# A change to a kernel

A Trainium2 kernel in raw Bass. Each change is traced through the code before it is run; then its result is given, and at the end why.

## The inputs

From the reference program:

~~~python
kernel_name = 'mk_gps_d2_gnn_r8_9a125d'
~~~

The reference program's inputs, by name, type and shape:

~~~text
x: float32 [384, 1024]
src: int32 [6144]
dst: int32 [6144]
edge_type_5: int32 [6144]
L0_gnn_edge_type_weights: float32 [4]
L0_gnn_wq: float32 [1024, 1024]
L0_gnn_bq: float32 [1024]
L0_gnn_wk: float32 [1024, 1024]
L0_gnn_bk: float32 [1024]
L0_gnn_wv: float32 [1024, 1024]
L0_gnn_bv: float32 [1024]
L0_gnn_wiq: float32 [1024, 1024]
L0_gnn_biq: float32 [1024]
L0_gnn_wik: float32 [1024, 1024]
L0_gnn_bik: float32 [1024]
L0_gnn_wiv: float32 [1024, 1024]
L0_gnn_biv: float32 [1024]
L0_gnn_wo: float32 [1024, 1024]
L0_gnn_bo: float32 [1024]
L0_mix_Wq: float32 [1024, 512]
L0_mix_Wk: float32 [1024, 512]
L0_mix_Wv: float32 [1024, 512]
L0_mix_Wo: float32 [512, 1024]
L0_mix_bo: float32 [1024]
L0_ffn_w1: float32 [512, 1024]
L0_ffn_b1: float32 [512]
L0_ffn_w2: float32 [1024, 512]
L0_ffn_b2: float32 [1024]
L1_gnn_W1: float32 [1024, 512]
L1_gnn_b1: float32 [512]
L1_gnn_Wg: float32 [4, 1024, 1]
L1_gnn_bg: float32 [4, 1]
L1_mix_Wq: float32 [1024, 1024]
L1_mix_bq: float32 [1024]
L1_mix_Wk: float32 [1024, 1024]
L1_mix_bk: float32 [1024]
L1_mix_Wv: float32 [1024, 1024]
L1_mix_bv: float32 [1024]
L1_mix_Wp: float32 [1024, 1024]
L1_mix_bp: float32 [1024]
L1_ffn_gate_W: float32 [1024, 8]
L1_ffn_W1: float32 [8, 1024, 256]
L1_ffn_b1: float32 [8, 256]
L1_ffn_W2: float32 [8, 256, 1024]
L1_ffn_b2: float32 [8, 1024]
~~~

## The kernel

This version passes the check below. Parts that the changes do not touch are left out, as marked.

~~~python
import concourse.bass as bass
from concourse import mybir
from contextlib import ExitStack
F32 = mybir.dt.float32
F32R = mybir.dt.float32r
BF16 = mybir.dt.bfloat16
F16 = mybir.dt.float16
I32 = mybir.dt.int32
U32 = mybir.dt.uint32
ALU = mybir.AluOpType
ACT = mybir.ActivationFunctionType
X = mybir.AxisListType.X
P = 128
N = 384
NT = N // P
D = 1024
KD = D // P
H0, DH = 16, 64
HID = 512
KH = HID // P
E = 6144
EC = E // P
NTYPE = 4
HOPS = 4
EXPERTS, EHID = 8, 256
HALF = 512
EPS = 1e-5
CLIP = 1e-5
ROUND = 12582912.0
NO_EDGE = -1.0e30
GROUPS = EC // 4
LATE = 5
RAW, RING, AHEAD = 3, 4, 3
ROWS = {}
_at = 0
for _n, _l in (("biv", D), ("bo", D), ("mix_bo", D), ("ffn_b1", HID), ("ffn_b2", D), ("gnn_b1", HID),
               ("wg0", D), ("bk", D), ("wg1", D), ("bv", D), ("wg2", D), ("bq", D), ("wg3", D), ("bp", D)):
    ROWS[_n] = (_at, _l)
    _at += _l
ROW_ORDER = list(ROWS)
ROW_SLOTS = 3
COLS = {"v1": 0, "q1": 8, "k1": 16, "q2": 24, "k2": 32, "e1": 40}
def schedule():
    steps, units = [], []
    def unit(name, i):
        steps.append(("unit", len(units), name, i))
        units.append((name, i))
    def run(name, a, b):
        for i in range(a, b):
            unit(name, i)
    steps.append(("transpose", "xn1"))
    for i in range(GROUPS):
        run("v1", i, i + 1) if i < KD else run("mk", i - KD, i - KD + 1)
        steps.append(("graph", i))
    run("v2", 0, 1)
    steps.append(("degree",))
    run("v2", 1, 2)
    steps.append(("norm",))
    run("v2", 2, 8)
    run("mv", 0, 4)
    run("mq", 0, 4)
# ... lines 62 to 143 left out
def evacuation_order(steps):
    steps = list(steps)
    for n in range(len(steps) - 1):
        if steps[n][0] == "scores" and steps[n][1] > 1 and steps[n + 1][0] == "unit":
            steps[n], steps[n + 1] = steps[n + 1], steps[n]
    return steps
STEPS, UNITS = schedule()
EVAC_STEPS = evacuation_order(STEPS)
UNIT_OF = {u: n for n, u in enumerate(UNITS)}
POOL_UNITS = {UNIT_OF[(name, i)] for name in ("k", "v", "q") for i in range(1, 8, 2)}
FEATURE_MAJOR = {"v1": "xn1", "mk": "xn1", "q1": "xn1", "k1": "xn1", "q2": "q1", "k2": "k1", "e1": "xn4"}
NODE_MAJOR = {"v2": ("v1", 4), "mv": ("xn1", 4), "mq": ("xn1", 4), "wo": ("o", 6), "g1": ("xn3", 4), "k": ("xn3", 4),
              "v": ("xn3", 4), "q": ("xn3", 4), "wp": ("y", 4), "e2": ("h", 8)}
STAGGERED = (("wo", 1), ("wp", 1), ("e2", 1))
def plan_banks():
    uses, fulls, where = [0] * 8, [0] * 8, {}
    def product(name, bank, unit=None):
        uses[bank] += 1
        if unit is None:
            fulls[bank] += 1
            where[name] = (bank, uses[bank], None, fulls[bank])
        else:
            where[name] = (bank, uses[bank], "unit", unit + 1)
# ... lines 167 to 259 left out
WHERE = plan_banks()
def sub_no(name, c, t):
    return {"mq": 0, "k": NT, "q": 3 * NT}[name] + NT * c + t + 1
def gps_kernel(nc, weights, x_in, edges, rows, cols, tiny, w1_in, w2_in, gate_in, eb2_in, out):
    with ExitStack() as ctx:
        def sem(name):
            return ctx.enter_context(nc.semaphore(name))
        base = (nc.sbuf_base + 63) // 64 * 64
        fence = ctx.enter_context(nc.sbuf_tensor("fence", [P, (nc.sbuf_usable_end - nc.sbuf_base) // 4 - 16], F32))
        del fence
        def at(name, shape, dt, kib):
            return nc.alloc_sbuf_tensor_at(name, shape, dt, offset=base + int(kib * 1024))
        XA, R0, R1, R2, R3, AT, MASK, CNT, RAWS, HIS, LOS, ROWS_AT, SMALL = (
            0, 12, 36, 60, 84.25, 108.25, 138.25, 142.75, 147.25, 159.25, 175.25, 191.25, 203.25)
        x_sb = at("x_sb", [P, NT, D], F32, XA)
        raw = at("raw", [P, RAW, D], F32, RAWS)
        w_hi = at("w_hi", [P, RING, D], F32R, HIS)
        w_lo = at("w_lo", [P, RING, D], F32R, LOS)
# ... lines 278 to 280 left out
        def pair(name, chunks, width, kib):
            return at(name, [P, 2, chunks, width], F32R, kib)
        TT = {"xn1": pair("xn1T", KD, N, R0), "v1": pair("v1T", KD, N, R1), "q1": pair("q1T", KD, N, R1),
# ... lines 284 to 307 left out
        v2 = at("v2", [P, 2, NT, D], F32R, R2)
# ... lines 309 to 319 left out
        base1 = at("base1", [P, NT, D], F32, R1)
        base2 = at("base2", [P, NT, D], F32, R1 + 12)
# ... lines 322 to 345 left out
        xn4 = at("xn4_nat", [P, NT, D], F32, R2)
# ... lines 347 to 389 left out
        bank = [ctx.enter_context(nc.psum_tensor(f"bank{b}", [P, 512], F32)) for b in range(8)]
        bank_full = [sem(f"bank_full{b}") for b in range(8)]
        bank_emptied = [sem(f"bank_emptied{b}") for b in range(8)]
        raw_landed = [sem(f"raw_landed{r}") for r in range(RAW)]
        hi_split = sem("hi_split")
        unit_split = sem("unit_split")
        pool_split = sem("pool_split")
        unit_done = sem("unit_done")
        act_hi = sem("act_hi")
        row_landed = [sem(f"row_landed{r}") for r in range(ROW_SLOTS)]
        x_landed = sem("x_landed")
        x_tile = [sem(f"x_tile{t}") for t in range(NT)]
        small_landed = sem("small_landed")
        edges_landed = sem("edges_landed")
        consts = sem("consts")
        onehots = sem("onehots")
        onehots_used = sem("onehots_used")
        key_ready = sem("key_ready")
# ... lines 408 to 419 left out
        k_twice = sem("k_twice")
        base1_ready, base2_ready = sem("base1_ready"), sem("base2_ready")
        ffn_landed = [sem(f"ffn_landed{w}") for w in range(2)]
        w_abs, w1_unit, w1_quant, w2_quant = (sem(n) for n in ("w_abs", "w1_unit", "w1_quant", "w2_quant"))
        sq_ready, rms_ready, quant_ready = sem("sq_ready"), sem("rms_ready"), sem("quant_ready")
        h_gelu = sem("h_gelu")
        aij_ready, msg_f, msg_ready = sem("aij_ready"), sem("msg_f"), sem("msg_ready")
        g_ready = sem("g_ready")
        base3_ready, base4_ready = sem("base3_ready"), sem("base4_ready")
# ... lines 429 to 434 left out
        v_chain, p_chain = sem("v_chain"), sem("p_chain")
        block = ctx.enter_context(nc.Block())
        def f(ap):
            return ap.bitcast(F32)
        def out_of(name):
            return bank[WHERE[name][0]]
        def wait_bank(pe, name):
            b, n, _, _ = WHERE[name]
            if n > 1:
                pe.wait_ge(bank_emptied[b], n - 1)
        def wait_full(eng, name):
            b, _, by, n = WHERE[name]
            eng.wait_ge(unit_done if by else bank_full[b], n)
        def full(ins, name):
            ins.then_inc(bank_full[WHERE[name][0]], 1)
        def wait_emptied(eng, name):
            b, n, _, _ = WHERE[name]
            eng.wait_ge(bank_emptied[b], n)
        def emptied(ins, name):
            ins.then_inc(bank_emptied[WHERE[name][0]], 1)
        def wait_unit(eng, name, i):
            eng.wait_ge(unit_done, UNIT_OF[(name, i)] + 1)
        def wait_split(eng, u):
            by_pool = u in POOL_UNITS
            eng.wait_ge(pool_split if by_pool else unit_split, sum((n in POOL_UNITS) == by_pool for n in range(u + 1)))
        def row_slot(name):
            i = ROW_ORDER.index(name)
            return i % ROW_SLOTS, 16 * (i // ROW_SLOTS + 1)
        def wait_row(eng, name):
            slot, n = row_slot(name)
            eng.wait_ge(row_landed[slot], n)
        def row(name, a=0, b=None):
            return row_sb[:, row_slot(name)[0], a:ROWS[name][1] if b is None else b]
        def bcast(ap, shape):
            return ap.unsqueeze(len(shape) - 1).to_broadcast(shape)
        def heads(ap):
            return ap.rearrange("p (h d) -> p h d", d=DH)
        @block.sync
        def _(sp):
            sp.dma_start(edge_i[:], edges).then_inc(edges_landed, 16)
            for t in range(NT):
                sp.dma_start(x_sb[:, t], x_in[t * P:(t + 1) * P, :]).then_inc(x_tile[t], 16)
            sp.dma_start(bias[:], cols).then_inc(small_landed, 16)
            sp.dma_start(tiny_sb[:], tiny.partition_broadcast(P)).then_inc(small_landed, 16)
            def load_row(name, free=None):
                if free:
                    free()
                o, n = ROWS[name]
                sp.dma_start(row(name), rows[o:o + n].partition_broadcast(P)).then_inc(row_landed[row_slot(name)[0]], 16)
            for s in STEPS:
                if s[0] == "unit":
                    _, u, name, i = s
                    if u >= RAW:
                        wait_split(sp, u - RAW)
                    sp.dma_start(raw[:, u % RAW, :], weights[u]).then_inc(raw_landed[u % RAW], 16)
                    if (name, i) == ("v1", 4):
                        for n in ROW_ORDER[:ROW_SLOTS]:
                            load_row(n)
                    if (name, i) == ("wo", 1):
                        wait_unit(sp, "q2", 7)
                        sp.dma_start(base1[:], x_in.rearrange("(t p) d -> p t d", p=P)).then_inc(x_landed, 16)
                        load_row("ffn_b1", lambda: wait_emptied(sp, "v2.1.2"))
                    if (name, i) == ("wo", 3):
                        wait_unit(sp, "k2", 7)
                        sp.dma_start(w2r[:], w2_in).then_inc(ffn_landed[1], 16)
                    if (name, i) == ("wo", 7):
                        wait_full(sp, "attend.15")
                        sp.dma_start(w1r[:], w1_in).then_inc(ffn_landed[0], 16)
                    if (name, i) == ("wo", 11):
                        load_row("ffn_b2", lambda: sp.wait_ge(base1_ready, NT))
                        load_row("gnn_b1")
                    if (name, i) == ("g1", 3):
                        load_row("wg0", lambda: wait_emptied(sp, "ffn_h.2"))
                        load_row("bk", lambda: sp.wait_ge(base2_ready, NT))
                    if (name, i) == ("k", 2):
                        load_row("wg1", lambda: wait_emptied(sp, "g1.0.2"))
                    if (name, i) == ("k", 6):
                        load_row("bv", lambda: sp.wait_ge(aij_ready, 1))
                    if (name, i) == ("v", 3):
                        load_row("wg2", lambda: wait_emptied(sp, "k.1.2"))
                    if (name, i) == ("v", 5):
                        load_row("bq", lambda: sp.wait_ge(aij_ready, 2))
                    if (name, i) == ("q", 2):
                        load_row("wg3", lambda: wait_emptied(sp, "v.1.2"))
                    if (name, i) == ("q", 4):
                        load_row("bp", lambda: sp.wait_ge(aij_ready, 3))
                    if (name, i) == ("wp", 3):
                        sp.wait_ge(base3_ready, NT)
                        sp.dma_start(gate[:], gate_in).then_inc(gate_landed, 16)
                        sp.wait_ge(eb2_zero, 1)
                        for j in range(3):
                            sp.dma_start(eb2[32 * j:32 * j + EXPERTS], eb2_in).then_inc(eb2_landed, 16)
            n = 0
            for c in range(2):
                for t in range(NT):
                    n += 1
                    sp.wait_ge(out_ready, n)
                    sp.dma_start(out[t * P:(t + 1) * P, c * HALF:(c + 1) * HALF],
                                 x_sb[:, t, c * HALF:(c + 1) * HALF]).then_inc(out_stored, 16)
            sp.wait_ge(out_stored, 16 * n)
        @block.gpsimd
        def _(pool):
            pn, pool_done = [0], set()
            def link(ins):
                pn[0] += 1
                ins.then_inc(p_chain, 1)
                pool.wait_ge(p_chain, pn[0])
            link(pool.memset(minus_round[:], -ROUND))
            pool.memset(minus_half[:], -0.5).then_inc(consts, 1)
# ... lines 544 to 555 left out
            pool.tensor_scalar(diag[:, 2 * P:3 * P], ident[:], 2.0 ** -96, None, ALU.mult).then_inc(consts, 1)
            def power(dst, src, scale, n):
                link(pool.tensor_scalar(dst, src, scale, EPS, ALU.mult, ALU.add))
                return pool.tensor_tensor(dst, dst, minus_half[:, 0:n], ALU.pow)
            def norm_power():
                for t in range(NT):
                    pool.wait_ge(ln_stats, NT * lns[0] + t + 1)
                    power(rstd[:, t:t + 1], mv[:, t, 1:2], 1.0, 1).then_inc(ln_rstd, 1)
                lns[0] += 1
            lns = [0]
            norm_power()
            for s in STEPS:
                if s[:2] in (("transpose", "xn3"), ("transpose", "xn4")):
                    norm_power()
                soft = s[0] == "unit" and (s[2], s[3]) in (("mq", 3), ("k", 3), ("k", 7), ("q", 3))
                for u in sorted(POOL_UNITS & {s[1] + AHEAD, s[1] + AHEAD + soft}) if s[0] == "unit" else ():
                    if u in pool_done:
                        continue
                    pool_done.add(u)
                    pool.wait_ge(hi_split, u + 1)
                    pool.tensor_tensor(w_lo[:, u % RING], raw[:, u % RAW], f(w_hi[:, u % RING]),
                                       ALU.subtract).then_inc(pool_split, 1)
                if s[0] == "hop_msg":
                    wait_emptied(pool, f"ai.{s[1]}")
                    pool.tensor_tensor(msg[:], msg[:], count[:], ALU.mult).then_inc(msg_f, 1)
                if s[0] == "unit" and s[2] == "k2":
                    wait_emptied(pool, f"k2.{s[3]}")
                    for r in range(2):
# ... lines 584 to 597 left out
                        ins = pool.tensor_tensor(mask[:], mask[:], picked[:, k % 2], ALU.add)
                        if k < NTYPE - 1:
                            link(ins)
                    ins.then_inc(mask_ready, 1)
                if s[0] == "attend" and s[1] == H0 - 1:
                    pool.wait_ge(x_landed, 16)
                    wait_row(pool, "bo")
                    wait_row(pool, "mix_bo")
                    link(pool.tensor_tensor(row("bo"), row("bo"), row("mix_bo"), ALU.add))
                    for t in range(NT):
                        pool.tensor_tensor(base1[:, t], base1[:, t], row("bo"), ALU.add).then_inc(base1_ready, 1)
                if s[0] == "ffn":
                    pool.wait_ge(power_ready, 1)
                    pool.tensor_tensor(power_out[:].rearrange("p a t -> p (a t)"), power_in[:].rearrange("p a t -> p (a t)"),
                                       minus_half[:], ALU.pow).then_inc(power_done, 1)
                    wait_row(pool, "ffn_b2")
                    for t in range(NT):
                        wait_emptied(pool, f"wo.0.{t}")
                        wait_emptied(pool, f"wo.1.{t}")
                        pool.tensor_tensor(base2[:, t], base1[:, t], row("ffn_b2"), ALU.add).then_inc(base2_ready, 1)
                    pool.wait_ge(sq_ready, NT)
                    power(q_s[:, 1], q_s[:, 0], 1.0 / HID, NT).then_inc(rms_ready, 1)
                if s[0] == "unit" and s[2:] == ("g1", 3):
                    for t in range(NT):
                        wait_emptied(pool, f"g1.0.{t}")
                        pool.tensor_tensor(x_sb[:, t, 0:HID], x_sb[:, t, 0:HID], g[:, t], ALU.add).then_inc(base4_ready, 1)
                if s == ("transpose_y", 0):
                    wait_row(pool, "bp")
                    pool.wait_ge(base4_ready, NT)
                    for t in range(NT):
                        pool.tensor_tensor(x_sb[:, t], x_sb[:, t], row("bp"), ALU.add).then_inc(p_chain, 1)
                        pn[0] += 1
                if s[0] == "hop_sum" and s[1] == HOPS - 1:
                    pool.wait_ge(p_chain, pn[0])
                    for t in range(NT):
                        wait_emptied(pool, f"hop.{HOPS - 1}.{t}")
                        pool.tensor_tensor(x_sb[:, t, HID:D], x_sb[:, t, HID:D], g[:, t], ALU.add).then_inc(base3_ready, 1)
                    wait_full(pool, f"hop.{HOPS - 1}.2")
                    pool.memset(eb2[:], 0.0).then_inc(eb2_zero, 1)
                if s[0] == "gate_weights":
                    pool.wait_ge(base3_ready, NT)
                    pool.memset(f(gate2[:]), 0.0).then_inc(gate_zero, 1)
                if s[0] == "gate":
                    pool.wait_ge(nat_ready, 3 * NT)
                    link(pool.iota(expert_i[:], pattern=[[1, EXPERTS]], base=0, channel_multiplier=0))
                    pool.tensor_copy(expert[:], expert_i[:]).then_inc(consts, 1)
                    for t in range(NT):
                        pool.tensor_tensor(x_sb[:, t], x_sb[:, t], xn4[:, t], ALU.add).then_inc(base4_ready, 1)
        @block.scalar
        def _(act):
            hi, split = [0], [0]
            def hi_part(dst, src, name=None, bias=0.0):
                if name:
                    wait_full(act, name)
                act.activation(dst, src, ACT.Identity, bias=bias).then_inc(act_hi, 1)
                hi[0] += 1
            def split_unit(u):
                act.wait_ge(raw_landed[u % RAW], 16 * (u // RAW + 1))
                if u >= RING:
                    act.wait_ge(unit_done, u - RING + 1)
                act.activation(w_hi[:, u % RING], raw[:, u % RAW], ACT.Copy).then_inc(hi_split, 1)
            def split_up_to(u):
                for n in range(split[0], min(u + 1, len(UNITS))):
                    split_unit(n)
                    split[0] = n + 1
            def chunk_hi(tname, k, name, col=None):
                b = 0.0 if col is None else bias[:, col:col + 1]
                hi_part(TT[tname][:, 0, k], out_of(name)[:, 0:N], name, b)
            def expert(i):
                wait_full(act, f"e1.{i}")
                if i >= 2:
                    act.wait_ge(h_scaled, 2 * (i - 2) + 2)
                emptied(act.activation(hf[:, i % 2], out_of(f"e1.{i}")[:, 0:N], ACT.Relu,
                                       bias=bias[:, COLS["e1"] + i:COLS["e1"] + i + 1]), f"e1.{i}")
                act.wait_ge(h_scaled, 2 * i + 1)
                hi_part(TT["h_a" if i < KD else "h_b"][:, 0, i % KD], hf[:, i % 2])
            def softmax(name, c):
                for t in range(NT):
                    dst = {"mq": mqn, "k": kf, "q": qf}[name]
                    dst = dst[:, t] if name == "mq" else dst[:, t, c * HALF:(c + 1) * HALF]
                    src = out_of(f"{name}.{c}.{t}")[:] if name == "mq" else dst
                    n = sub_no(name, c, t)
                    act.wait_ge(q_max, n)
# ... lines 681 to 689 left out
            for s in EVAC_STEPS:
# ... lines 691 to 710 left out
                if kind == "unit":
                    _, u, name, i = s
                    split_up_to(u + AHEAD)
                    if name in ("v1", "q1", "k1"):
                        if (name, i) == ("q1", 0):
                            wait_unit(act, "v2", 7)
                        if (name, i) == ("k1", 0):
                            wait_full(act, "mixo.3")
# ... lines 719 to 760 left out
                if kind == "gate_rows":
                    hi_part(cwT[:], out_of("cwT")[:, 0:N], "cwT")
                    act.wait_ge(eb2_landed, 48)
                    act.activation(eb2_parts[:], eb2[:], ACT.Copy).then_inc(eb2_hi, 1)
                    for e in range(EXPERTS):
                        wait_full(act, f"cw.{e}")
# ... lines 767 to 807 left out
                if kind == "ffn":
# ... lines 809 to 812 left out
                    for t in range(NT):
                        wait_emptied(act, f"ffn_h.{t}")
                        act.activation(hn[:, t], hn[:, t], ACT.Gelu).then_inc(h_gelu, 1)
                        act.wait_ge(h_gelu, t + 1)
                        if t:
                            act.wait_ge(sq_ready, t)
                        act.activation(junk[:, 0:HID], hn[:, t], ACT.Square, accum_out=q_s[:, 0, t:t + 1]).then_inc(sq_ready, 1)
                if kind == "hop_row":
                    n = s[1]
                    wait_full(act, f"ai.{n}")
                    act.wait_ge(aij_ready, n + 1)
                    for t in range(NT):
                        ins = act.activation(msg[:, t], out_of(f"ai.{n}")[:, 0:N], ACT.Tanh, bias=aij[:, 1, t:t + 1])
# ... lines 826 to 852 left out
                if kind == "gate_weights":
                    act.wait_ge(gate_landed, 16)
                    act.wait_ge(gate_zero, 1)
                    act.activation(gate2[:, 0, :, 0:EXPERTS], gate[:].rearrange("p (k e) -> p k e", e=EXPERTS),
                                   ACT.Copy).then_inc(gate_hi, 1)
                if kind == "gate_pick":
                    wait_emptied(act, "logits")
# ... lines 860 to 862 left out
        def _(dve):
            vn, hi, split, late = [0], [0], [0], []
            def link(ins):
                vn[0] += 1
                ins.then_inc(v_chain, 1)
                dve.wait_ge(v_chain, vn[0])
            def note(ins):
                vn[0] += 1
                ins.then_inc(v_chain, 1)
            def noted():
                dve.wait_ge(v_chain, vn[0])
            def lo_part(dst, src, hi_ap, name=None, col=None):
                hi[0] += 1
                dve.wait_ge(act_hi, hi[0])
                if col is None:
                    ins = dve.tensor_tensor(dst, src, f(hi_ap), ALU.subtract)
                else:
                    ins = dve.scalar_tensor_tensor(dst, src, bias[:, col:col + 1], f(hi_ap), ALU.add, ALU.subtract)
                if name:
                    emptied(ins, name)
                return ins
            def split_unit(u):
                if u in POOL_UNITS:
                    return
                dve.wait_ge(hi_split, u + 1)
                dve.tensor_tensor(w_lo[:, u % RING], raw[:, u % RAW], f(w_hi[:, u % RING]),
                                  ALU.subtract).then_inc(unit_split, 1)
            def split_up_to(u):
                for n in range(split[0], min(u + 1, len(UNITS))):
                    split_unit(n)
                    split[0] = n + 1
            def chunk_lo(tname, k, name, col=None):
                t = TT[tname]
                lo_part(t[:, 1, k], out_of(name)[:, 0:N], t[:, 0, k], name, col)
            lns = [0]
            def half_stats(src, t, c):
                note(dve.bn_stats(stats[:, t, c], src[:, t, c * HALF:(c + 1) * HALF]))
            def tile_stats(t):
                noted()
                dve.bn_aggr(mv[:, t], stats[:, t]).then_inc(ln_stats, 1)
                lns[0] += 1
            def layer_norm(src, dst, t):
                n = (lns[0] - 1) // NT * NT + t + 1
                dve.wait_ge(ln_rstd, n)
                dve.wait_ge(ln_stats, n)
                dve.tensor_scalar(dst[:, t], src[:, t], mv[:, t, 0:1], rstd[:, t:t + 1], ALU.subtract,
                                  ALU.mult).then_inc(nat_ready, 1)
            def softmax_heads(name, c, t):
# ... lines 911 to 922 left out
                dve.tensor_reduce(h8[:, n % 2], heads(src), X, ALU.max, negate=True).then_inc(q_max, 1)
            def softmax_heads_end(name, c, t, scale=None):
                tile = {"mq": mqn, "k": kf, "q": qf}[name]
                tile = tile[:, t] if name == "mq" else tile[:, t, c * HALF:(c + 1) * HALF]
# ... lines 927 to 937 left out
            def softmax(name, c):
                for t in range(NT + 1):
                    if t < NT:
                        softmax_heads(name, c, t)
                    if t:
                        softmax_heads_end(name, c, t - 1, 0.125 if name == "mq" else None)
                    if t == 1:
                        split_up_to(split[0])
            def hidden_quant():
# ... lines 947 to 954 left out
                for t in range(NT + 1):
                    if t < NT:
                        note(dve.tensor_scalar(hn[:, t], hn[:, t], q_s[:, 5, t:t + 1], ROUND, ALU.mult, ALU.add))
                    if t:
                        dve.wait_ge(v_chain, vn[0] - (t < NT))
                        dve.tensor_scalar(hq[:, t - 1], hn[:, t - 1], ROUND, None, ALU.subtract).then_inc(quant_ready, 1)
                quant_back(2)
                noted()
            def quant_rows(factor):
                link(dve.tensor_scalar(q_s[:, 3], q_s[:, 3], CLIP, None, ALU.max))
                link(dve.reciprocal(q_s[:, 4], q_s[:, 3]))
                link(dve.scalar_tensor_tensor(q_s[:, 5], q_s[:, 4], 127.0, factor, ALU.mult, ALU.mult))
            def quant_back(n):
                note(dve.tensor_scalar(q_s[:, 5 + n], q_s[:, 3], 1.0 / 127.0, w_s[:, 1, n - 1:n], ALU.mult, ALU.mult))
            def norm_quant():
# ... lines 970 to 986 left out
                for t in range(NT + 1):
                    if t < NT:
                        note(dve.tensor_scalar(xn2[:, t], base1[:, t], mv[:, t, 0:1], q_s[:, 5, t:t + 1], ALU.subtract, ALU.mult))
                    if t:
                        dve.wait_ge(v_chain, vn[0] - (t < NT))
                        dve.tensor_scalar(xq[:, t - 1], xn2[:, t - 1], ROUND, ROUND, ALU.add, ALU.subtract).then_inc(quant_ready, 1)
                quant_back(1)
                noted()
            def expert_split(i):
                e = i // 2
                tile = TT["h_a"] if i < KD else TT["h_b"]
                wait_emptied(dve, f"e1.{i}")
                wait_emptied(dve, f"cw.{e}")
                dve.tensor_tensor(hf[:, i % 2], hf[:, i % 2], cw_row[:, e], ALU.mult).then_inc(h_scaled, 1)
                dve.wait_ge(h_scaled, 2 * i + 1)
                hi[0] += 1
                dve.wait_ge(act_hi, hi[0])
                dve.tensor_tensor(tile[:, 1, i % KD], hf[:, i % 2], f(tile[:, 0, i % KD]), ALU.subtract).then_inc(h_scaled, 1)
            def dead_edges(q):
                pr = f"keys.{q}"
                wait_full(dve, pr)
                for j in range(4):
                    c = 4 * q + j
                    ins = dve.scalar_tensor_tensor(same[:, c % 2], out_of(pr)[:, j * P:(j + 1) * P], key[:, c:c + 1],
                                                   later[:], ALU.is_equal, ALU.mult, accum_out=dead[:, c:c + 1])
                    if j == 3:
                        emptied(ins, pr)
                        wait_emptied(dve, pr)
                    else:
                        link(ins)
# ... lines 1017 to 1052 left out
            for s in EVAC_STEPS:
# ... lines 1054 to 1096 left out
                if kind == "unit":
# ... lines 1098 to 1122 left out
                    if name in NODE_MAJOR and i % NODE_MAJOR[name][1] == NODE_MAJOR[name][1] - 1:
                        c = i // NODE_MAJOR[name][1]
                        sl = slice(c * HALF, (c + 1) * HALF)
                        if name in ("v2", "v"):
# ... lines 1127 to 1137 left out
                            for t in range(NT):
                                wait_emptied(dve, f"{name}.{c}.{t}")
                                if name == "v2":
                                    low, high, src = v2[:, 1, t, sl], v2[:, 0, t, sl], v2f[:, t, sl]
                                else:
                                    low, high = v_lo[:, t, 4 * c:4 * c + 4], v_hi[:, t, 4 * c:4 * c + 4, 0:P]
# ... lines 1144 to 1150 left out
                            if name == "k":
                                for t in range(NT):
                                    dve.wait_ge(q_ready, sub_no(name, c, t))
                                    lo_part(k2n[:, 1, t, sl], kf[:, t, sl], k2n[:, 0, t, sl]).then_inc(node_split, 1)
                        if name == "wo":
                            for t in range(NT):
                                dve.wait_ge(base1_ready, t + 1)
                                wait_full(dve, f"wo.{c}.{t}")
                                pr = f"wo.{c}.{t}"
                                emptied(dve.tensor_tensor_reduce(out=base1[:, t, sl], in0=out_of(pr)[:], in1=base1[:, t, sl],
                                                                 scale=1.0, scalar=-3.0e38, op0=ALU.add, op1=ALU.max,
                                                                 accum_out=span[:, 0, c, t:t + 1]), pr)
                                wait_emptied(dve, pr)
                                half_stats(base1, t, c)
                                note(dve.tensor_reduce(span[:, 1, c, t:t + 1], base1[:, t, sl], X, ALU.min))
                        if name == "g1":
                            wait_row(dve, "gnn_b1")
                            for t in range(NT):
                                wait_full(dve, f"g1.0.{t}")
                                emptied(dve.tensor_tensor(g[:, t], out_of(f"g1.0.{t}")[:], row("gnn_b1"), ALU.add), f"g1.0.{t}")
                            for t in range(NT):
                                wait_emptied(dve, f"g1.0.{t}")
                                lo_part(g2[:, 1, t], g[:, t], g2[:, 0, t]).then_inc(g_ready, 1)
                        if name == "wp":
                            for t in range(NT):
                                dve.wait_ge(base3_ready, t + 1)
                                wait_full(dve, f"wp.{c}.{t}")
                                emptied(dve.tensor_tensor(x_sb[:, t, sl], x_sb[:, t, sl], out_of(f"wp.{c}.{t}")[:], ALU.add),
                                        f"wp.{c}.{t}")
                                wait_emptied(dve, f"wp.{c}.{t}")
                                half_stats(x_sb, t, c)
                                if c == 1:
                                    tile_stats(t)
                                    if t:
                                        layer_norm(x_sb, xn4, t - 1)
                            if c == 1:
                                layer_norm(x_sb, xn4, NT - 1)
                                split_up_to(late.pop())
                        if name == "e2":
                            for t in range(NT):
                                dve.wait_ge(base4_ready, 2 * NT)
                                wait_full(dve, f"e2.{c}.{t}")
                                dve.tensor_tensor(x_sb[:, t, sl], x_sb[:, t, sl], out_of(f"e2.{c}.{t}")[:],
                                                  ALU.add).then_inc(out_ready, 1)
                    if name == "e1" and i >= LATE:
                        expert_split(i)
                if kind == "mix0_kT":
# ... lines 1198 to 1252 left out
                if kind == "ffn_mean":
# ... lines 1254 to 1262 left out
                    if w == 1:
                        link(ins)
                        dve.tensor_scalar(w2q[:].rearrange("p a b -> p (a b)"), w2r[:], ROUND, None, ALU.subtract).then_inc(w2_quant, 1)
                    else:
                        ins.then_inc(w1_unit, 1)
                if kind == "ffn":
                    norm_quant()
                    split_up_to(late.pop())
                    for k in range(KD // 2):
                        pr = f"xqT.{k}"
                        wait_full(dve, pr)
                        emptied(dve.tensor_scalar(xqT[:, 2 * k:2 * k + 2], out_of(pr)[:].bitcast(BF16)[:, 0:2 * N].rearrange(
                            "p (a n) -> p a n", a=2), 127.0, -128.0, ALU.min, ALU.max), pr)
                    wait_row(dve, "ffn_b1")
                    for t in range(NT):
                        wait_full(dve, f"ffn_h.{t}")
                        emptied(dve.scalar_tensor_tensor(hn[:, t], out_of(f"ffn_h.{t}")[:], q_s[:, 6, t:t + 1], row("ffn_b1"),
                                                         ALU.mult, ALU.add), f"ffn_h.{t}")
                    hidden_quant()
                    for k in range(KH // 2):
                        pr = f"hqT.{k}"
                        wait_full(dve, pr)
                        emptied(dve.tensor_scalar(hqT[:, 2 * k:2 * k + 2], out_of(pr)[:].bitcast(BF16)[:, 0:2 * N].rearrange(
                            "p (a n) -> p a n", a=2), 127.0, -128.0, ALU.min, ALU.max), pr)
                    for t in range(NT):
                        dve.wait_ge(base2_ready, t + 1)
                        for c in range(2):
                            pr = f"ffn_o.{t}.{c}"
                            sl = slice(c * HALF, (c + 1) * HALF)
                            wait_full(dve, pr)
                            emptied(dve.scalar_tensor_tensor(x_sb[:, t, sl], out_of(pr)[:], q_s[:, 7, t:t + 1], base2[:, t, sl],
                                                             ALU.mult, ALU.add), pr)
                            wait_emptied(dve, pr)
                            half_stats(x_sb, t, c)
                        tile_stats(t)
                        if t:
                            layer_norm(x_sb, xn3, t - 1)
                    layer_norm(x_sb, xn3, NT - 1)
                if kind == "hop_dot":
                    n = s[1]
# ... lines 1303 to 1305 left out
                    for t in range(NT):
                        for j in range(2):
                            dve.wait_ge(v_chain, vn[0] - (t + j > 0))
                            note(dve.tensor_tensor_reduce(out=gjunk[:, j], in0=g[:, t], in1=row(f"wg{n}", j * HID, (j + 1) * HID),
                                                          scale=1.0, scalar=0.0, op0=ALU.mult, op1=ALU.add,
                                                          accum_out=aij[:, j, t:t + 1]))
                    noted()
                    dve.tensor_scalar(aij[:, 1], aij[:, 1], tiny_sb[:, 4 + n:5 + n], None, ALU.add).then_inc(aij_ready, 1)
                if kind == "hop_msg":
                    n = s[1]
                    wait_emptied(dve, f"ai.{n}")
                    dve.wait_ge(msg_f, n + 1)
                    lo_part(msg2[:, 1], msg[:], msg2[:, 0]).then_inc(msg_ready, 1)
                if kind == "hop_sum":
                    n = s[1]
                    for t in range(NT):
                        pr = f"hop.{n}.{t}"
                        if n == 0:
                            dve.wait_ge(base4_ready, t + 1)
                        wait_full(dve, pr)
                        emptied(dve.tensor_tensor(g[:, t], g[:, t], out_of(pr)[:], ALU.add), pr)
                    if n < HOPS - 1:
                        for t in range(NT):
                            wait_emptied(dve, f"hop.{n}.{t}")
                            lo_part(g2[:, 1, t], g[:, t], g2[:, 0, t]).then_inc(g_ready, 1)
                if kind == "context":
                    dve.memset(f(ctx1[:]), 0.0).then_inc(ctx_f, 1)
                    dve.wait_ge(ctx_f, 1)
                    for b in range(3):
# ... lines 1335 to 1338 left out
                        for r in range(2):
                            hs = slice(64 * r, 64 * r + 64)
                            js = slice(3 * b, 3 * b + np_)
                            note(dve.tensor_tensor(ctx1[hs, 1, js, hs], src[hs, :, hs], f(ctx1[hs, 0, js, hs]), ALU.subtract))
                            ins = dve.tensor_tensor(ctx1[hs, 1, js, P + r], src[hs, :, P], f(ctx1[hs, 0, js, P + r]),
                                                    ALU.subtract)
                            if r == 1:
                                emptied(ins, f"context.{b}")
# ... lines 1347 to 1368 left out
                if kind == "gate_weights":
                    dve.wait_ge(gate_hi, 1)
                    dve.tensor_tensor(gate2[:, 1, :, 0:EXPERTS], gate[:].rearrange("p (k e) -> p k e", e=EXPERTS),
                                      f(gate2[:, 0, :, 0:EXPERTS]), ALU.subtract).then_inc(gate_ready, 1)
                if kind == "gate":
                    wait_full(dve, "logitsT")
# ... lines 1375 to 1400 left out
                if kind == "gate_rows":
# ... lines 1402 to 1404 left out
                    low = slice(32, 64)
                    dve.tensor_tensor(eb2_parts[low], eb2[low], f(eb2_parts[low]), ALU.subtract).then_inc(eb2_ready, 1)
                    for i in range(LATE):
                        expert_split(i)
        @block.tensor
        def _(pe):
            HI, LO = 0, 1
            PASSES = ((HI, HI), (HI, LO), (LO, HI))
            def products(dst, terms):
                last = None
                for n, (a, b) in enumerate(terms):
                    for m, (pa, pb) in enumerate(PASSES):
                        last = pe.matmul(dst, a(pa), b(pb), start=(n == 0 and m == 0),
                                         stop=(n == len(terms) - 1 and m == 2))
                return last
            def transposes(name, srcs):
                wait_bank(pe, name)
                for n, src in enumerate(srcs):
                    last = pe.transpose(out_of(name)[:, n * P:(n + 1) * P], src, ident[:])
                full(last, name)
            def spread(name, col):
                wait_bank(pe, name)
                for t in range(NT):
                    last = pe.matmul(out_of(name)[:, t * P:(t + 1) * P], col(t).to_broadcast([P, P]), ident[:],
                                     start=True, stop=True)
                full(last, name)
# ... lines 1431 to 1433 left out
            def keys(q):
                pr = f"keys.{q}"
                wait_bank(pe, pr)
                for j in range(4):
                    c = 4 * q + j
                    for h in range(2):
                        last = pe.matmul(out_of(pr)[:, j * P:(j + 1) * P], key_part[:, h, c:c + 1].to_broadcast([P, P]),
                                         ident_h[:], start=(h == 0), stop=(h == 1))
                full(last, pr)
            for s in STEPS:
# ... lines 1444 to 1655 left out
                if kind == "hop_row":
                    n = s[1]
                    pe.wait_ge(aij_ready, n + 1)
                    spread(f"ai.{n}", lambda t: aij[:, 0, t:t + 1])
                if kind == "hop_sum":
# ... lines 1661 to 1714 left out
def kernel(**inputs):
# ... lines 1716 to 1719 left out
    def feature_major(w):
        k, m = w.shape
        return w.reshape(k // P, P, m // P, P).transpose(2, 1, 0, 3).reshape(-1, P, D)
    def node_major(w):
        k, m = w.shape
        return w.reshape(k // (2 * P), 2, P, m // HALF, HALF).transpose(3, 0, 2, 1, 4).reshape(m // HALF, k // (2 * P), P, D)
# ... lines 1726 to 1736 left out
    rows = {"biv": a["L0_gnn_biv"], "bo": a["L0_gnn_bo"], "mix_bo": a["L0_mix_bo"], "ffn_b1": a["L0_ffn_b1"],
            "ffn_b2": a["L0_ffn_b2"], "gnn_b1": a["L1_gnn_b1"], "bk": a["L1_mix_bk"], "bv": a["L1_mix_bv"],
            "bq": a["L1_mix_bq"], "bp": a["L1_mix_bp"]} | {f"wg{n}": a["L1_gnn_Wg"][n, :, 0] for n in range(HOPS)}
# ... lines 1740 to 1754 left out
    args = [nc.dram_tensor(n, v.shape, mybir.dt.from_np(v.dtype), kind="ExternalInput").ap() for n, v in arrays.items()]
    args.append(nc.dram_tensor("out", (N, D), F32, kind="ExternalOutput").ap())
# ... lines 1757 to 1759 left out
~~~

## The check

Each version is built for the chip and then run in the instruction-level simulator with its race detector on. The run must end, and the outputs must be finite and agree with the reference within bounds. A version can fail by a data race, a semaphore race, a deadlock, NaN or inf, wrong values, a read of memory that it has not written, or a refusal by the build. The simulator fills memory that was never written with NaN and refuses most reads of bytes that still belong to an earlier tile.

## Change 1, to the kernel above

~~~diff
--- before.py
+++ after.py
@@ -39,6 +39,7 @@
     _at += _l
 ROW_ORDER = list(ROWS)
 ROW_SLOTS = 3
+LOADED = [n for n in ROW_ORDER if n not in ("bo", "mix_bo", "ffn_b2", "bp")]
 COLS = {"v1": 0, "q1": 8, "k1": 16, "q2": 24, "k2": 32, "e1": 40}
 def schedule():
     steps, units = [], []
@@ -393,11 +394,12 @@
         raw_landed = [sem(f"raw_landed{r}") for r in range(RAW)]
         hi_split = sem("hi_split")
         unit_split = sem("unit_split")
-        pool_split = sem("pool_split")
+        lo_landed, minus_hi = [sem(f"lo_landed{r}") for r in range(RING)], sem("minus_hi")
         unit_done = sem("unit_done")
         act_hi = sem("act_hi")
         row_landed = [sem(f"row_landed{r}") for r in range(ROW_SLOTS)]
         x_landed = sem("x_landed")
+        bias_added, b2_landed, x1_added, bp_added = (sem(n) for n in ("bias_added", "b2_landed", "x1_added", "bp_added"))
         x_tile = [sem(f"x_tile{t}") for t in range(NT)]
         small_landed = sem("small_landed")
         edges_landed = sem("edges_landed")
@@ -456,9 +458,12 @@
             eng.wait_ge(unit_done, UNIT_OF[(name, i)] + 1)
         def wait_split(eng, u):
             by_pool = u in POOL_UNITS
-            eng.wait_ge(pool_split if by_pool else unit_split, sum((n in POOL_UNITS) == by_pool for n in range(u + 1)))
+            if by_pool:
+                eng.wait_ge(lo_landed[u % RING], 16 * sum(n in POOL_UNITS for n in range(u % RING, u + 1, RING)))
+            else:
+                eng.wait_ge(unit_split, sum(n not in POOL_UNITS for n in range(u + 1)))
         def row_slot(name):
-            i = ROW_ORDER.index(name)
+            i = LOADED.index(name)
             return i % ROW_SLOTS, 16 * (i // ROW_SLOTS + 1)
         def wait_row(eng, name):
             slot, n = row_slot(name)
@@ -488,12 +493,15 @@
                         wait_split(sp, u - RAW)
                     sp.dma_start(raw[:, u % RAW, :], weights[u]).then_inc(raw_landed[u % RAW], 16)
                     if (name, i) == ("v1", 4):
-                        for n in ROW_ORDER[:ROW_SLOTS]:
-                            load_row(n)
+                        load_row("biv")
+                        load_row("ffn_b1")
+                        load_row("gnn_b1")
                     if (name, i) == ("wo", 1):
                         wait_unit(sp, "q2", 7)
                         sp.dma_start(base1[:], x_in.rearrange("(t p) d -> p t d", p=P)).then_inc(x_landed, 16)
-                        load_row("ffn_b1", lambda: wait_emptied(sp, "v2.1.2"))
+                        o, n = ROWS["ffn_b2"]
+                        for t in range(NT):
+                            sp.dma_start(base2[:, t], rows[o:o + n].partition_broadcast(P)).then_inc(b2_landed, 16)
                     if (name, i) == ("wo", 3):
                         wait_unit(sp, "k2", 7)
                         sp.dma_start(w2r[:], w2_in).then_inc(ffn_landed[1], 16)
@@ -501,11 +509,9 @@
                         wait_full(sp, "attend.15")
                         sp.dma_start(w1r[:], w1_in).then_inc(ffn_landed[0], 16)
                     if (name, i) == ("wo", 11):
-                        load_row("ffn_b2", lambda: sp.wait_ge(base1_ready, NT))
-                        load_row("gnn_b1")
+                        load_row("wg0")
                     if (name, i) == ("g1", 3):
-                        load_row("wg0", lambda: wait_emptied(sp, "ffn_h.2"))
-                        load_row("bk", lambda: sp.wait_ge(base2_ready, NT))
+                        load_row("bk", lambda: wait_emptied(sp, "ffn_h.2"))
                     if (name, i) == ("k", 2):
                         load_row("wg1", lambda: wait_emptied(sp, "g1.0.2"))
                     if (name, i) == ("k", 6):
@@ -516,10 +522,8 @@
                         load_row("bq", lambda: sp.wait_ge(aij_ready, 2))
                     if (name, i) == ("q", 2):
                         load_row("wg3", lambda: wait_emptied(sp, "v.1.2"))
-                    if (name, i) == ("q", 4):
-                        load_row("bp", lambda: sp.wait_ge(aij_ready, 3))
                     if (name, i) == ("wp", 3):
-                        sp.wait_ge(base3_ready, NT)
+                        sp.wait_ge(base3_ready, 16 * NT)
                         sp.dma_start(gate[:], gate_in).then_inc(gate_landed, 16)
                         sp.wait_ge(eb2_zero, 1)
                         for j in range(3):
@@ -562,6 +566,9 @@
                     pool.wait_ge(ln_stats, NT * lns[0] + t + 1)
                     power(rstd[:, t:t + 1], mv[:, t, 1:2], 1.0, 1).then_inc(ln_rstd, 1)
                 lns[0] += 1
+            def spread_row(name, t, dst):
+                o, n = ROWS[name]
+                return pool.dma_start(dst[:, t], rows[o:o + n].partition_broadcast(P), accum_op=ALU.add)
             lns = [0]
             norm_power()
             for s in STEPS:
@@ -572,9 +579,8 @@
                     if u in pool_done:
                         continue
                     pool_done.add(u)
-                    pool.wait_ge(hi_split, u + 1)
-                    pool.tensor_tensor(w_lo[:, u % RING], raw[:, u % RAW], f(w_hi[:, u % RING]),
-                                       ALU.subtract).then_inc(pool_split, 1)
+                    pool.wait_ge(minus_hi, sum(n <= u for n in POOL_UNITS))
+                    pool.dma_start(w_lo[:, u % RING], raw[:, u % RAW], accum_op=ALU.add).then_inc(lo_landed[u % RING], 16)
                 if s[0] == "hop_msg":
                     wait_emptied(pool, f"ai.{s[1]}")
                     pool.tensor_tensor(msg[:], msg[:], count[:], ALU.mult).then_inc(msg_f, 1)
@@ -601,48 +607,44 @@
                     ins.then_inc(mask_ready, 1)
                 if s[0] == "attend" and s[1] == H0 - 1:
                     pool.wait_ge(x_landed, 16)
-                    wait_row(pool, "bo")
-                    wait_row(pool, "mix_bo")
-                    link(pool.tensor_tensor(row("bo"), row("bo"), row("mix_bo"), ALU.add))
-                    for t in range(NT):
-                        pool.tensor_tensor(base1[:, t], base1[:, t], row("bo"), ALU.add).then_inc(base1_ready, 1)
+                    for t in range(NT):
+                        spread_row("bo", t, base1).then_inc(bias_added, 16)
+                    pool.wait_ge(bias_added, 16 * NT)
+                    for t in range(NT):
+                        spread_row("mix_bo", t, base1).then_inc(base1_ready, 16)
                 if s[0] == "ffn":
                     pool.wait_ge(power_ready, 1)
                     pool.tensor_tensor(power_out[:].rearrange("p a t -> p (a t)"), power_in[:].rearrange("p a t -> p (a t)"),
                                        minus_half[:], ALU.pow).then_inc(power_done, 1)
-                    wait_row(pool, "ffn_b2")
-                    for t in range(NT):
-                        wait_emptied(pool, f"wo.0.{t}")
-                        wait_emptied(pool, f"wo.1.{t}")
-                        pool.tensor_tensor(base2[:, t], base1[:, t], row("ffn_b2"), ALU.add).then_inc(base2_ready, 1)
+                    pool.wait_ge(b2_landed, 16 * NT)
+                    for t in range(NT):
+                        pool.dma_start(base2[:, t], base1[:, t], accum_op=ALU.add).then_inc(base2_ready, 16)
                     pool.wait_ge(sq_ready, NT)
                     power(q_s[:, 1], q_s[:, 0], 1.0 / HID, NT).then_inc(rms_ready, 1)
                 if s[0] == "unit" and s[2:] == ("g1", 3):
                     for t in range(NT):
                         wait_emptied(pool, f"g1.0.{t}")
-                        pool.tensor_tensor(x_sb[:, t, 0:HID], x_sb[:, t, 0:HID], g[:, t], ALU.add).then_inc(base4_ready, 1)
+                        pool.dma_start(x_sb[:, t, 0:HID], g[:, t], accum_op=ALU.add).then_inc(x1_added, 16)
                 if s == ("transpose_y", 0):
-                    wait_row(pool, "bp")
-                    pool.wait_ge(base4_ready, NT)
-                    for t in range(NT):
-                        pool.tensor_tensor(x_sb[:, t], x_sb[:, t], row("bp"), ALU.add).then_inc(p_chain, 1)
-                        pn[0] += 1
+                    pool.wait_ge(x1_added, 16 * NT)
+                    for t in range(NT):
+                        spread_row("bp", t, x_sb).then_inc(bp_added, 16)
                 if s[0] == "hop_sum" and s[1] == HOPS - 1:
-                    pool.wait_ge(p_chain, pn[0])
+                    pool.wait_ge(bp_added, 16 * NT)
                     for t in range(NT):
                         wait_emptied(pool, f"hop.{HOPS - 1}.{t}")
-                        pool.tensor_tensor(x_sb[:, t, HID:D], x_sb[:, t, HID:D], g[:, t], ALU.add).then_inc(base3_ready, 1)
+                        pool.dma_start(x_sb[:, t, HID:D], g[:, t], accum_op=ALU.add).then_inc(base3_ready, 16)
                     wait_full(pool, f"hop.{HOPS - 1}.2")
                     pool.memset(eb2[:], 0.0).then_inc(eb2_zero, 1)
                 if s[0] == "gate_weights":
-                    pool.wait_ge(base3_ready, NT)
+                    pool.wait_ge(base3_ready, 16 * NT)
                     pool.memset(f(gate2[:]), 0.0).then_inc(gate_zero, 1)
                 if s[0] == "gate":
                     pool.wait_ge(nat_ready, 3 * NT)
                     link(pool.iota(expert_i[:], pattern=[[1, EXPERTS]], base=0, channel_multiplier=0))
                     pool.tensor_copy(expert[:], expert_i[:]).then_inc(consts, 1)
                     for t in range(NT):
-                        pool.tensor_tensor(x_sb[:, t], x_sb[:, t], xn4[:, t], ALU.add).then_inc(base4_ready, 1)
+                        pool.dma_start(x_sb[:, t], xn4[:, t], accum_op=ALU.add).then_inc(base4_ready, 16)
         @block.scalar
         def _(act):
             hi, split = [0], [0]
@@ -656,6 +658,9 @@
                 if u >= RING:
                     act.wait_ge(unit_done, u - RING + 1)
                 act.activation(w_hi[:, u % RING], raw[:, u % RAW], ACT.Copy).then_inc(hi_split, 1)
+                if u in POOL_UNITS:
+                    act.wait_ge(hi_split, u + 1)
+                    act.activation(w_lo[:, u % RING], f(w_hi[:, u % RING]), ACT.Copy, scale=-1.0).then_inc(minus_hi, 1)
             def split_up_to(u):
                 for n in range(split[0], min(u + 1, len(UNITS))):
                     split_unit(n)
@@ -1154,7 +1159,7 @@
                                     lo_part(k2n[:, 1, t, sl], kf[:, t, sl], k2n[:, 0, t, sl]).then_inc(node_split, 1)
                         if name == "wo":
                             for t in range(NT):
-                                dve.wait_ge(base1_ready, t + 1)
+                                dve.wait_ge(base1_ready, 16 * NT)
                                 wait_full(dve, f"wo.{c}.{t}")
                                 pr = f"wo.{c}.{t}"
                                 emptied(dve.tensor_tensor_reduce(out=base1[:, t, sl], in0=out_of(pr)[:], in1=base1[:, t, sl],
@@ -1173,7 +1178,7 @@
                                 lo_part(g2[:, 1, t], g[:, t], g2[:, 0, t]).then_inc(g_ready, 1)
                         if name == "wp":
                             for t in range(NT):
-                                dve.wait_ge(base3_ready, t + 1)
+                                dve.wait_ge(base3_ready, 16 * NT)
                                 wait_full(dve, f"wp.{c}.{t}")
                                 emptied(dve.tensor_tensor(x_sb[:, t, sl], x_sb[:, t, sl], out_of(f"wp.{c}.{t}")[:], ALU.add),
                                         f"wp.{c}.{t}")
@@ -1188,7 +1193,7 @@
                                 split_up_to(late.pop())
                         if name == "e2":
                             for t in range(NT):
-                                dve.wait_ge(base4_ready, 2 * NT)
+                                dve.wait_ge(base4_ready, 16 * NT)
                                 wait_full(dve, f"e2.{c}.{t}")
                                 dve.tensor_tensor(x_sb[:, t, sl], x_sb[:, t, sl], out_of(f"e2.{c}.{t}")[:],
                                                   ALU.add).then_inc(out_ready, 1)
@@ -1285,7 +1290,7 @@
                         emptied(dve.tensor_scalar(hqT[:, 2 * k:2 * k + 2], out_of(pr)[:].bitcast(BF16)[:, 0:2 * N].rearrange(
                             "p (a n) -> p a n", a=2), 127.0, -128.0, ALU.min, ALU.max), pr)
                     for t in range(NT):
-                        dve.wait_ge(base2_ready, t + 1)
+                        dve.wait_ge(base2_ready, 16 * NT)
                         for c in range(2):
                             pr = f"ffn_o.{t}.{c}"
                             sl = slice(c * HALF, (c + 1) * HALF)
@@ -1321,7 +1326,7 @@
                     for t in range(NT):
                         pr = f"hop.{n}.{t}"
                         if n == 0:
-                            dve.wait_ge(base4_ready, t + 1)
+                            dve.wait_ge(x1_added, 16 * NT)
                         wait_full(dve, pr)
                         emptied(dve.tensor_tensor(g[:, t], g[:, t], out_of(pr)[:], ALU.add), pr)
                     if n < HOPS - 1:
~~~

### Trace

1. The diff, hunk by hunk.
   - `LOADED` drops bo, mix_bo, ffn_b2 and bp from the row slots.
   - Semaphores: `pool_split` goes; `lo_landed[0..3]`, `minus_hi`, `bias_added`, `b2_landed`, `x1_added` and `bp_added` come.
   - `wait_split` and `row_slot` use the new names.
   - SP: biv, ffn_b1 and gnn_b1 load at v1.4. ffn_b2 goes three times into `base2` at wo.1. wg0 loads at wo.11 with no `free`, bk at g1.3. bp's load goes, and the base3 wait becomes 48.
   - Pool: `w_lo`, `base1`, `base2` and `x_sb` are now updated by accumulating DMAs.
   - ACT: writes `-w_hi` into `w_lo` for Pool units.
   - DVE: waits on base1, base2, base3, base4 and x1_added become 48.

2. Row slots. The new indices are biv 0, ffn_b1 1, gnn_b1 2, wg0 0, bk 1, wg1 2, bv 0, wg2 1, bq 2, wg3 0. Each reload has an earlier tenant.
   - bk replaces ffn_b1 after `ffn_h.2` is emptied, which is the instruction that reads `row("ffn_b1")`.
   - wg1 replaces gnn_b1 after `g1.0.2`; bv replaces wg0 after aij_ready 1; wg2 replaces bk after `k.1.2`; bq replaces wg1 after aij_ready 2; wg3 replaces bv after `v.1.2`.
   - Landing counts are 16, 32, 48 and (wg3) 64 on slot 0, and match `i // ROW_SLOTS + 1`.

3. Does wg0 overwrite biv before its reader is finished? It has no `free`. At wo.11, SP has already passed `wait_split(sp, wo.8)`. wo is not in POOL_UNITS, so that is a `unit_split` count from DVE. DVE issues this split after the v2 evacuations and after its own `wait_emptied(dve, "v2.c.t")`, in DVE program order. The old code freed slot 0 on exactly `v2.1.2`. The count carries that event, so the reload is ordered. The row also landed before DVE read it.

4. Weight low parts. For Pool unit u, ACT waits `unit_done >= u-3`, writes `w_hi[u%4]`, waits `hi_split >= u+1`, then writes `w_lo[u%4] = -hi`.
   - PE's reads of the slot's previous tenant, unit u-4, are finished by that unit_done wait, and they themselves followed the previous low write.
   - Pool waits `minus_hi >= ` the number of Pool units up to u: 1 for the first, 12 for the last. ACT makes one increment per Pool unit in unit order.
   - The DMA then adds raw, giving raw - hi, the same value as the old subtraction.

5. Can `lo_landed` be met by the wrong DMA? The Trainium skill's DMA page says that two transfers in flight on one semaphore can satisfy an intermediate count. Here the semaphore is per slot. The next Pool unit in the slot is u+4 or later, and its ACT writes wait for unit_done of u, for which PE needed the full count. Only one is in flight per semaphore. `range(u % 4, u + 1, 4)` counts the Pool units of that slot: if the first is u=r, 16; the next, 32. SP refills `raw[u%3]` for u+3 after `wait_split(sp, u)`, so the DMA's read of raw has finished; ACT's read of raw preceded minus_hi.

6. Is that DMA legal? It is issued from GpSimd. The skill puts accumulation and casting on SWDGE, and says a float32r destination always casts. Both needs point to the same issuer. Whether the two combined in one DMA are accepted is something the Trainium skill does not say. The destination name is still F32R for the matmul. This stays a residual risk.

7. base1. SP's x load is awaited with x_landed 16. Three bo DMAs raise bias_added to 48, Pool waits for 48, then three mix_bo DMAs raise base1_ready to 48. A missing wait between the two accumulates would lose an addition, by the skill's rule that nothing holds the destination bytes; `pool.wait_ge(bias_added, 16 * NT)` supplies it. Inside each group the tiles t are disjoint. DVE waits for 48, the full total, even for t=0.

8. base2 is written much earlier now. It lies at R1+12, 48 to 60 KiB. v1T and q1T span R1, 36 to 60 KiB, so both tenants cover it. `wait_unit(sp, "q2", 7)` shows PE has finished q1T, and v1T was finished before q1T. The region would be damaged if another tensor used 48 to 60 KiB during attention; the allocations at lines 284-307, 309-319 and 322-345 are left out, so this is not decided by printed lines. No printed tensor sits there.

9. The base2 accumulate drops `wait_emptied` for wo.0.t and wo.1.t. What orders its read of base1? `pool.wait_ge(power_ready, 1)` remains. The power input comes from DVE's statistics over base1; DVE executed `wait_emptied(dve, pr)` for every wo tile before computing them. The line raising power_ready is in the left-out part of norm_quant, but Pool reads all of `power_in` after it, so it must follow all tiles' statistics. The ffn_b2 preload is covered by b2_landed 48. DVE reads base2 only after base2_ready 48.

10. x_sb chain.
   - x1_added: g tile t is read after `g1.0.t` emptied. The first writer of g afterwards is hop_sum 0, which waits for x1_added 48.
   - bp: Pool waits for x1_added 48, then accumulates all 1024 columns.
   - Last hop: Pool waits for bp_added 48, then adds g into HID:D after `hop.3.t` emptied. The columns overlap bp's, and the wait orders them.
   - wp on DVE waits for base3_ready 48, which carries the earlier totals.
   - gate: nat_ready 9 shows that xn4 is written and x_sb read; e2 waits for base4_ready 48. The old 2*NT count included the first three, now on x1_added; the new total of 3 x 16 agrees.

11. Asynchronous reads of g next to `pool.memset(eb2[:])`. Formerly the Pool reads preceded the memset in program order; now only `wait_full(hop.3.2)` precedes it. If eb2 overlaid g or the upper half of x_sb this would race. eb2's address is in left-out lines. The gate load and the gate2 memset both wait for base3_ready 48. The question stays open for eb2 alone.

12. Removed p_chain work: the x_sb adds no longer increment p_chain, and `pn[0] += 1` went with them, so later `link` calls still match. The removed bo link likewise took both. No wait on `pool_split` is left in printed lines.

13. Deadlock. Pool waits for b2_landed, which SP issues at wo.1 after q2.7; PE's q2 does not need Pool's ffn step. The minus_hi increment sits beside hi_split in ACT order, so Pool is blocked no earlier than before. SP lost one wait on base1_ready. No cycle appears.

14. Weighing. Every printed chain closes with a full-multiple-of-16 wait. The riskiest new access is the accumulate into `w_lo`, closed by minus_hi before and lo_landed after. What remains is possible only: early use of 48-60 KiB, eb2's location, and cast with accumulate into F32R. A pass is the likelier forecast.

Verdict before the run: it passes the check (chance of passing: 69 in 100).

### Result

The version passed the check. It also gave the right result on a Trainium2 chip.

## Why change 1 passed

A near version failed with a semaphore race:

~~~text
SemaphoreRace: Pool (I-621) increments semaphore 121:pool_split from 16 to 32 and is not ordered after PE (I-7359)'s wait for it >= 16, which can be met by Pool (I-613) (incremented it to 16) and also by this update: on hardware the wait may pass after either.
~~~

From that version to this one:

~~~diff
--- before.py
+++ after.py
@@ -395,5 +395,5 @@
         hi_split = sem("hi_split")
         unit_split = sem("unit_split")
-        pool_split, minus_hi = sem("pool_split"), sem("minus_hi")
+        lo_landed, minus_hi = [sem(f"lo_landed{r}") for r in range(RING)], sem("minus_hi")
         unit_done = sem("unit_done")
         act_hi = sem("act_hi")
@@ -459,6 +459,8 @@
         def wait_split(eng, u):
             by_pool = u in POOL_UNITS
-            eng.wait_ge(pool_split if by_pool else unit_split,
-                        (16 if by_pool else 1) * sum((n in POOL_UNITS) == by_pool for n in range(u + 1)))
+            if by_pool:
+                eng.wait_ge(lo_landed[u % RING], 16 * sum(n in POOL_UNITS for n in range(u % RING, u + 1, RING)))
+            else:
+                eng.wait_ge(unit_split, sum(n not in POOL_UNITS for n in range(u + 1)))
         def row_slot(name):
             i = LOADED.index(name)
@@ -579,5 +581,5 @@
                     pool_done.add(u)
                     pool.wait_ge(minus_hi, sum(n <= u for n in POOL_UNITS))
-                    pool.dma_start(w_lo[:, u % RING], raw[:, u % RAW], accum_op=ALU.add).then_inc(pool_split, 16)
+                    pool.dma_start(w_lo[:, u % RING], raw[:, u % RAW], accum_op=ALU.add).then_inc(lo_landed[u % RING], 16)
                 if s[0] == "hop_msg":
                     wait_emptied(pool, f"ai.{s[1]}")
~~~

The place most likely to break was the completion count of the accumulating DMAs into `w_lo`. Units `u` and `u+2` can both be Pool units, and ACT needs only `unit_done >= u-1` before it prepares `u+2`, so both DMAs can be in flight. In the near version both raised `pool_split`. The message shows PE's wait for 16, met by Pool I-613, while I-621's update from 16 to 32 is not ordered after that wait.

The rule comes from the message and from the Trainium skill's DMA page: two DMAs in flight on one semaphore can fill each other's counts, since engines finish separately.

This version uses `.then_inc(lo_landed[u % RING], 16)`. `u` and `u+2` fall in different slots. The next Pool unit in the slot is at least `u+4`, and ACT writes its `w_hi` and `w_lo` only after `act.wait_ge(unit_done, u - RING + 1)`, which needs PE to have consumed `u`. Pool then waits on `minus_hi`. So only one DMA per semaphore is open. `wait_split` counts only that slot's Pool units.

The accumulates on `base1` and `x_sb` are kept apart by `bias_added`, `x1_added`, `bp_added` and `base3_ready`, each awaited at the full 48.

The trace in hindsight. The forecast was right. Step 5 decided it: it named the shared-semaphore hazard and closed it with the per-slot count. The 12 Pool units, the row counts up to 64 and the totals of 48 recount correctly. Step 11 is false in "now only `wait_full(hop.3.2)` precedes it": the `bp_added` wait and `wait_emptied(pool, f"hop.{HOPS - 1}.{t}")` also stand before the memset, though none waits for the DMAs' reads of `g`. Steps 8, 9 and 11 rested on left-out lines, and step 3 partly on the left-out schedule. The simulator pass and the chip result show that accumulate into F32R builds and works, and that no harm came from early `base2` use or the `eb2` memset in those runs.

To carry over. When compute writes become DMAs, find which of them can be in flight together and give each its own semaphore, or a per-slot one whose reuse is ordered behind the consumer's wait or behind the earlier DMA's completion. Wait for the full total wherever several DMAs that can be in flight together share one.
